# A change to a kernel

A Trainium2 kernel in Tile for eight cores. Each change is traced through the code before it is run; then its result is given, and at the end why.

## The inputs

From the reference program:

~~~python
kernel_name = 'mk_xattn_seq_d1_seqx_r4_59430a'
~~~

The reference program's inputs, by name, type and shape, before any split over the cores:

~~~text
x: bfloat16 [32, 128, 512]
ctx_2048: bfloat16 [32, 128, 512]
mask_1x1xSxS2_fc1: bfloat16 [1, 1, 128, 128]
mask_Bx1xSxS2_ff1: bfloat16 [32, 1, 128, 128]
L0_xattn_ln1_s: bfloat16 [512]
L0_xattn_ln1_b: bfloat16 [512]
L0_xattn_w_qkv: bfloat16 [512, 1536]
L0_xattn_b_qkv: bfloat16 [1536]
L0_xattn_w_ao: bfloat16 [512, 512]
L0_xattn_b_ao: bfloat16 [512]
L0_xattn_ln2_s: bfloat16 [512]
L0_xattn_ln2_b: bfloat16 [512]
L0_xattn_w_q: bfloat16 [512, 512]
L0_xattn_b_q: bfloat16 [512]
L0_xattn_w_kv: bfloat16 [512, 1024]
L0_xattn_b_kv: bfloat16 [1024]
L0_xattn_w_co: bfloat16 [512, 512]
L0_xattn_b_co: bfloat16 [512]
L0_xattn_ln3_s: bfloat16 [512]
L0_xattn_ln3_b: bfloat16 [512]
L0_xattn_w1: bfloat16 [512, 2048]
L0_xattn_b1: bfloat16 [2048]
L0_xattn_w2: bfloat16 [2048, 512]
L0_xattn_b2: bfloat16 [512]
~~~

## The kernel

This version passes the check below.

~~~python
import concourse.bass as bass
import concourse.tile as tile
from concourse import mybir
from concourse.masks import make_identity
from concourse.replica_groups import get_dma_mask_from_physical, logical_to_physical_core_id
F32 = mybir.dt.float32
BF = mybir.dt.bfloat16
A = mybir.AluOpType
AF = mybir.ActivationFunctionType
P = 128
H = 512
NH = 16
HD = 32
NB = 4
C4 = 4
EPS = 1e-5
SHIFT = 10000.0
INV = 1.0 / (HD ** 0.5)
SEQ = [('b', 0), ('b', 1), ('b', 2), ('b', 3), ('c', 0), ('c', 1), ('c', 2), ('d', (0,)), ('c', 3), ('d', (1,)), ('d', (2,)), ('d', (3,))]
PIECES = [[(0, H)], [(0, H)], [(0, H)], [(0, H // 2), (H // 2, H)]]
DMA_T = {('b', 2), ('d', 3), ('c', 3), ('b', 1), ('c', 2), ('b', 0), ('d', 1), ('b', 3), ('a', 3)}
MM_BANKS = 6
KEEP = 0.6
EVAC = 5.0
BIAS = {('dpre', (1, 2)): 5.9, ('mlp1', (1, 2)): -10.9, ('mlp1', (0, 1)): -17.6, ('cpre', 2): -129.4, ('dpre', (0, 1)): 2.8, ('mlp2', (2,)): 5.7,
        ('mlp2', (0, 1)): -4.1, ('load', 'sv'): -107.2, ('vec_table', 1): -41.5, ('enc_v', 1): -42.8, ('a', 3): -15.9, ('load', 'sq'): -55.6,
        ('enc_T', 0): -40.7, ('load', ('enc', 2)): -33.4, ('fold_bias', 'ao'): 3.1, ('enc_T', 2): 51.2, ('mlp2', (3,)): 6.3, ('dpre', (3,)): -0.4,
        ('load', 'ck'): -34.4, ('b_', 3): -6.0, ('a', 0): 37.9, ('load', 'sk'): -18.7, ('cpre', 0): 7.8, ('a', 1): 4.3,
        ('cpre', 1): -4.0, ('enc_v', 3): -9.3, ('mlp1', (1,)): 7.8, ('b_', 2): -2.2, ('enc_T', 1): 6.2, ('enc_k', 0): 18.1,
        ('c_', 1): 0.5, ('mlp1', (2,)): -9.0, ('c_', 3): -19.2, ('dpre', (2,)): 3.2, ('enc_k', 3): -5.2, ('c_', 2): -6.0,
        ('load', ('x', 1)): 8.8, ('enc_v', 2): -4.3, ('c_', 0): -5.2, ('fold_bias', 'co'): -13.3, ('enc_T', 3): -13.2, ('mlp1', (3,)): 20.0,
        ('enc_v', 0): -20.2, ('cpre', 3): 7.7, ('load', ('x', 2)): 3.8, ('enc_k', 1): 2.2, ('mlp2', (0,)): -13.7, ('load', ('enc', 0)): 2.3,
        ('load', ('enc', 1)): -4.3, ('a', 2): 2.1, ('b_', 0): 21.8, ('mlp1', (0,)): -26.8}
ENGINE = {('v', 0): 'DVE', ('enc_v', 1): 'ACT', ('sum', 'b_', 0): 'ACT', ('ke', 2): 'DVE', ('a', 2): 'ACT', ('q2e', 0): 'ACT',
        ('a', 0): 'ACT', ('b_', 2): 'DVE', ('ke', 1): 'DVE', ('b_', 0): 'ACT', ('d', 1): 'DVE', ('cpre', 0): 'ACT',
        ('v', 2): 'ACT', ('cpre', 3): 'ACT', ('xn', 'ln2_s', 2): 'ACT', ('v', 3): 'ACT', ('sum', 'b_', 3): 'ACT', ('sub', 'b_', 1): 1,
        ('xn', 'ln3_s', 0): 'ACT', ('sum', 'b_', 2): 'ACT', ('ke', 0): 'DVE', ('sub', 'c_', 2): 3, ('c_', 3): 'DVE', ('sub', 'b_', 3): 4,
        ('ke', 3): 'DVE', ('qe', 1): 'DVE', ('b_', 1): 'DVE', ('xn', 'ln3_s', 2): 'ACT', ('d', 3): 'ACT', ('enc_v', 0): 'DVE',
        ('sum', 'c_', 2): 'ACT', ('a', 1): 'DVE'}
_SH = ("core_a", "core_b", "hbm")
def input_shard_spec():
    return {
        "x": (_SH, None, None),
        "ctx_2048": (_SH, None, None),
        "mask_Bx1xSxS2_ff1": (_SH, None, None, None),
    }
ROWS = [[("L0_xattn_ln1_s", 4), ("L0_xattn_ln1_b", 4), ("L0_xattn_b_qkv", 12)],
        [("L0_xattn_ln2_s", 4), ("L0_xattn_ln2_b", 4), ("L0_xattn_ln3_s", 4), ("L0_xattn_ln3_b", 4), ("L0_xattn_b_q", 4),
         ("L0_xattn_b_kv", 8), ("L0_xattn_b1", 16)]]
class _Buf:
    def __init__(self, tag, bufs, make):
        self.tag, self.bufs, self.make = tag, bufs, make
        self.users, self.tile, self.given = [], None, False
class _Op:
    __slots__ = ("eng", "cost", "fn", "deps", "allocs", "prio", "start", "end", "left", "succ", "lat", "room")
class _Plan:
    def __init__(self):
        self.ops, self.last_w, self.readers = [], {}, {}
        self.tag = None
    def add(self, eng, cost, fn, rd=(), wr=(), after=(), lat=0.0):
        op = _Op()
        op.eng, op.cost, op.fn, op.prio, op.start, op.lat = eng, cost, fn, (BIAS.get(self.tag, 0.0), len(self.ops)), None, lat
        op.room = None
        deps, op.allocs = set(after), []
        for k in (*rd, *wr):
            b = k[0] if isinstance(k, tuple) and isinstance(k[0], _Buf) else k
            if isinstance(b, _Buf):
                if b not in op.allocs:
                    op.allocs.append(b)
                    b.users.append(op)
        for k in rd:
            deps.update(self.last_w.get(k, ()))
            self.readers.setdefault(k, []).append(op)
        for k in wr:
            deps.update(self.last_w.get(k, ()))
            deps.update(self.readers.pop(k, ()))
            self.last_w[k] = [op]
        deps.discard(op)
        op.deps = deps
        self.ops.append(op)
        return op
    def rank(self):
        waiting = {op: 0 for op in self.ops}
        for op in self.ops:
            for d in op.deps:
                waiting[d] += 1
        level = {op: 0.0 for op in self.ops}
        todo = [op for op in self.ops if not waiting[op]]
        while todo:
            op = todo.pop()
            level[op] += op.cost + (op.lat + 1.9 if op.lat else 0.0)
            op.prio = (-level[op] - op.prio[0] - (EVAC if op.eng != "PE" and any(b.tag == "mm" for b in op.allocs) else 0.0), op.prio[1])
            for d in op.deps:
                level[d] = max(level[d], level[op] + (0.2 if d.eng != op.eng else 0.0))
                waiting[d] -= 1
                if not waiting[d]:
                    todo.append(d)
    @staticmethod
    def room(banks, op):
        out = []
        for k, b in enumerate(banks):
            if b is None:
                out.append((0.0, k))
            elif all(u.start is not None for u in b.users):
                out.append((max(u.end + (0.0 if u.eng == op.eng else 0.2) for u in b.users), k))
        return sorted(out)
    def emit(self, filler):
        self.rank()
        free, given, order = {}, {}, []
        dma_free = 0.0
        banks = [None] * 8
        for op in self.ops:
            op.succ = []
        for op in self.ops:
            op.left = len(op.deps)
            for d in op.deps:
                d.succ.append(op)
        ready = [op for op in self.ops if not op.left]
        while ready:
            best = {}
            held = sum(b is not None and b.tag == "mm" and any(u.start is None for u in b.users) for b in banks)
            cap = 4 if any(len(op.allocs) > 3 and op.allocs[-1].tag == "S" for op in ready) else MM_BANKS
            for op in ready:
                t = free.get(op.eng, 0.0)
                blocked = False
                banks_wanted = 0
                for d in op.deps:
                    t = max(t, d.end if d.eng == op.eng else d.end + 0.2)
                for b in op.allocs:
                    if b.given:
                        continue
                    if not b.bufs:
                        banks_wanted += 1
                        if b.tag == "mm" and any(d.start is None for u in b.users for d in u.deps if d not in b.users):
                            blocked = True
                            break
                        continue
                    g = given.get(b.tag, [])
                    if len(g) >= b.bufs:
                        for u in g[-b.bufs].users:
                            if u.start is None:
                                blocked = True
                                break
                            t = max(t, u.end + (0.0 if u.eng == op.eng else 0.2))
                    if blocked:
                        break
                if blocked:
                    continue
                if banks_wanted:
                    room = self.room(banks, op)
                    if len(room) < banks_wanted or banks_wanted == 1 and held >= cap:
                        continue
                    t = max(t, room[banks_wanted - 1][0])
                best.setdefault(op.eng, []).append((t, op))
            assert best, "no operation can run"
            pick = None
            for eng, cand in best.items():
                t0 = max(min(t for t, _ in cand), free.get(eng, 0.0))
                t, op = min(((t, op) for t, op in cand if t <= t0 + 0.03), key=lambda c: c[1].prio)
                if pick is None or t < pick[0]:
                    pick = (t, op)
            t, op = pick
            new = [b for b in op.allocs if not b.given and not b.bufs]
            for b, (_, k) in zip(new, self.room(banks, op)):
                banks[k], b.bank = b, k
                op.room = _ if op.room is None else min(op.room, _)
            op.start = t
            free[op.eng] = t + op.cost
            op.end = t + op.cost
            if op.lat:
                dma_free = max(dma_free, t + 1.1) + op.lat
                op.end = dma_free + 0.95
            for b in op.allocs:
                if not b.given:
                    b.given = True
                    given.setdefault(b.tag, []).append(b)
            order.append(op)
            ready.remove(op)
            for n in op.succ:
                n.left -= 1
                if not n.left:
                    ready.append(n)
        assert len(order) == len(self.ops)
        order.sort(key=lambda o: o.start)
        idle = 0.0
        for op in order:
            if op.eng == "PE":
                if op.room is not None and op.start > 3.0:
                    n = int(KEEP * (op.start - max(idle, op.room)) / 0.27)
                    if n > 0:
                        filler([b for b in op.allocs if not b.bufs][0].bank, n)
                idle = op.end
            for b in op.allocs:
                b.tile = b.tile or (b.make() if b.bufs else b.make(b.bank))
            op.fn()
def kernel(tc, ins, outs):
    nc = tc.nc
    x_d, e_d = ins["x"], ins["ctx_2048"]
    W = {k[len("L0_xattn_"):]: v for k, v in ins.items() if k.startswith("L0_xattn_")}
    out_d = outs[0]
    import contextlib
    with contextlib.ExitStack() as es:
        const = es.enter_context(tc.tile_pool(name="const", bufs=1))
        work = es.enter_context(tc.tile_pool(name="work", bufs=2))
        psum = es.enter_context(tc.tile_pool(name="psum", bufs=1, space=bass.MemoryType.PSUM))
        plan = _Plan()
        add = plan.add
        COL = 0.53e-3
        def buf(tag, shape, dtype, bufs):
            return _Buf(tag, bufs, lambda: work.tile(shape, dtype, name=tag, bufs=bufs))
        def mm(shape=(P, H), dtype=F32):
            return _Buf("mm", 0, lambda k: psum.tile(list(shape), dtype, name=f"bank{k}"))
        ident = const.tile([P, P], BF, name="ident")
        mhalf = const.tile([P, 1], F32, name="mhalf")
        hund = const.tile([P, H], BF, name="hund")
        sv1 = [const.tile([P, NH, HD + 1], BF, name=f"sv{b}") for b in range(NB)]
        cv1 = [const.tile([P, NH, HD + 1], BF, name=f"cv{b}") for b in range(NB)]
        add("Pool", 0.6, lambda: make_identity(nc, ident[:]), wr=["ident"])
        add("Pool", 0.1, lambda: nc.gpsimd.memset(mhalf[:], -0.5), wr=["mhalf"])
        share = const.tile([P, H], BF, name="share")
        add("DVE", 0.6, lambda: nc.vector.memset(hund[:], 100.0), wr=["hund"])
        add("DVE", 0.6, lambda: nc.vector.memset(share[:], SHIFT / HD / 100.0), wr=["share"])
        primer = const.tile([P, 1], F32, name="primer")
        add("ACT", 1.5, lambda: nc.scalar.activation(out=primer[:], in_=hund[:, 0:1], func=AF.Exp, scale=-1.0), rd=["hund"], wr=["primer"])
        def ones():
            for t in (*sv1, *cv1):
                nc.vector.memset(t[:, :, HD:HD + 1], 1.0)
        add("DVE", 0.2, ones, wr=["ones"])
        def warm(bank=0, n=8):
            wps = psum.tile([P, H], F32, name=f"bank{bank}")
            for i in range(n):
                nc.tensor.matmul(wps[:], lhsT=hund[:, 0:P], rhs=hund[:], start=True, stop=True)
        add("PE", 3.4, warm, rd=["hund"])
        xt = const.tile([P, NB, H], BF, name="xt")
        enc = const.tile([P, NB, H], BF, name="enc")
        encT = const.tile([P, C4, NB, P], BF, name="encT")
        off = {}
        vrows = []
        for k, rows in enumerate(ROWS):
            n_rows = sum(n for _, n in rows)
            vrows.append((const.tile([n_rows, P], BF, name=f"vrow{k}"), const.tile([P, n_rows], F32, name=f"vcol{k}"), n_rows))
            r = 0
            for name, n in rows:
                off[name[len("L0_xattn_"):]] = (k, r)
                r += n
        def col(name, i, n=1):
            k, o = off[name]
            return vrows[k][1][:, o + i:o + i + n]
        def row_load(k, name, n, q):
            r = off[name[len("L0_xattn_"):]][1]
            q.dma_start(out=vrows[k][0][r:r + n, :], in_=ins[name].rearrange("(n p) -> n p", p=P))
        def load(mb, fn, key, eng="SP", cost=0.4, after=()):
            tag, plan.tag = plan.tag, ("load", key)
            add(eng, cost, fn, wr=[key], lat=mb * 3.15, after=after)
            plan.tag = tag
        late = []
        def x_load(b):
            load(0.125, lambda: nc.sync.dma_start(out=xt[:, b, :], in_=x_d[b]), ("x", b))
        x_load(0)
        for name, n in ROWS[0]:
            load(0.01, lambda name=name, n=n: row_load(0, name, n, nc.sync), name)
        w_t = {}
        def w_load(key, name, lo, c0, c1, kc, n):
            t = w_t.get(key)
            if t is None:
                t = w_t[key] = const.tile([P, kc, n], BF, name="w_" + key)
            src = W[name].rearrange("(c p) n -> p c n", p=P)
            return t, src
        def w_piece(key, name, lo=0, after=()):
            t, src = w_load(key, name, lo, 0, C4, C4, H)
            load(0.5, lambda: nc.sync.dma_start(out=t[:], in_=src[:, :, lo:lo + H]), key, after=after)
        def w1_piece(i, after=()):
            t, src = w_load("w1", "w1", 0, 0, C4, C4, 4 * H)
            load(0.5, lambda: nc.sync.dma_start(out=t[:, :, i * H:(i + 1) * H], in_=src[:, :, i * H:(i + 1) * H]), ("w1", i), after=after)
        def w2_piece(i, after=()):
            t, src = w_load("w2", "w2", 0, 0, C4, 16, H)
            load(0.5, lambda: nc.sync.dma_start(out=t[:, 4 * i:4 * i + 4, :], in_=src[:, 4 * i:4 * i + 4, :]), ("w2", i), after=after)
        for b in range(NB):
            load(0.125, lambda b=b: nc.sync.dma_start(out=enc[:, b, :], in_=e_d[b]), ("enc", b))
        w_piece("ck", "w_kv", 0)
        w_piece("sq", "w_qkv", 0)
        w_piece("sk", "w_qkv", H)
        x_load(1)
        w_piece("sv", "w_qkv", 2 * H)
        x_load(2)
        x_load(3)
        w_piece("cv", "w_kv", H)
        w_piece("ao", "w_ao")
        mself = const.tile([P, P], BF, name="mself")
        mcross = const.tile([P, NB, P], BF, name="mcross")
        bcast = {}
        def bcast_load(name):
            t = bcast[name] = const.tile([P, H], BF, name=name + "_bc")
            load(0.12, lambda: nc.gpsimd.dma_start(out=t[:], in_=W[name][:].unsqueeze(0).to_broadcast([P, H])), name + "_bc", "Pool", 0.6)
        bq = {n: const.tile([P, 4], F32, name=n + "_s") for n in ("b_qkv", "b_q")}
        def vec_table(k, bname):
            vrow, vcol, n_rows = vrows[k]
            t = mm((P, n_rows), BF)
            add("PE", 0.1, lambda: nc.tensor.transpose(t.tile[:], vrow[:], ident[0:n_rows, 0:n_rows]),
                rd=["ident"] + [name for name, _ in ROWS[k]], wr=[t])
            def fin():
                nc.vector.tensor_copy(vcol[:], t.tile[:])
                nc.vector.tensor_single_scalar(out=bq[bname][:], in_=col(bname, 0, 4), scalar=INV, op=A.mult)
            add("DVE", 0.3, fin, rd=[t], wr=[f"vcol{k}"])
        def layernorm_T(b, src, src_key, names, vk, dst, dst_key, dma, eng):
            mv, st, rs = buf("mv", [P, 2], F32, 4), buf("st", [P, 6], F32, 4), buf("rs", [P, 1], F32, 4)
            xn = buf("xn", [P, H], BF, 2)
            def stats():
                nc.vector.bn_stats(st.tile[:], src())
                nc.vector.bn_aggr(mv.tile[:], st.tile[:])
            add("DVE", 0.75, stats, rd=[src_key], wr=[st, mv])
            def rstd():
                nc.gpsimd.tensor_scalar(out=rs.tile[:], in0=mv.tile[:, 1:2], scalar1=EPS, scalar2=1.0, op0=A.add, op1=A.mult)
                nc.gpsimd.tensor_tensor(out=rs.tile[:], in0=rs.tile[:], in1=mhalf[:], op=A.pow)
            add("Pool", 0.75, rstd, rd=[mv, "mhalf"], wr=[rs])
            if ENGINE.get(("xn", names[0], b), "DVE") == "DVE":
                add("DVE", 0.33, lambda: nc.vector.tensor_scalar(out=xn.tile[:], in0=src(), scalar1=mv.tile[:, 0:1], scalar2=rs.tile[:],
                                                                 op0=A.subtract, op1=A.mult), rd=[src_key, mv, rs], wr=[xn])
            else:
                nb = buf("nb", [P, 1], F32, 4)
                add("Pool", 0.25, lambda: nc.gpsimd.tensor_scalar(out=nb.tile[:], in0=mv.tile[:, 0:1], scalar1=rs.tile[:], scalar2=-1.0,
                                                                 op0=A.mult, op1=A.mult), rd=[mv, rs], wr=[nb])
                add("ACT", 0.72, lambda: nc.scalar.activation(out=xn.tile[:], in_=src(), func=AF.Identity, bias=nb.tile[:], scale=rs.tile[:]),
                    rd=[src_key, rs, nb], wr=[xn])
            if dma:
                pt = buf("lnraw", [P, C4, P], BF, 2)
                add("SP", 1.15, lambda: nc.sync.dma_start_transpose(pt.tile[:], xn.tile[:]), rd=[xn], wr=[pt], lat=0.45)
            else:
                pt = mm((P, C4, P), BF)
                def tr():
                    for c in range(C4):
                        nc.tensor.transpose(pt.tile[:, c, :], xn.tile[:, c * P:(c + 1) * P], ident[:])
                add("PE", 4 * P * COL, tr, rd=[xn, "ident"], wr=[pt])
            def gb():
                for c in range(C4):
                    if eng == "DVE":
                        nc.vector.tensor_scalar(out=dst(c), in0=pt.tile[:, c, :], scalar1=col(names[0], c), scalar2=col(names[1], c),
                                                op0=A.mult, op1=A.add)
                    else:
                        nc.scalar.activation(out=dst(c), in_=pt.tile[:, c, :], func=AF.Identity, bias=col(names[1], c), scale=col(names[0], c))
            add(eng, 1.05 if eng == "DVE" else 1.4, gb, rd=[pt, vk], wr=[dst_key])
        def proj_T(out, w, w_key, lhs, lhs_keys, evac):
            ps = mm((P, C4, P))
            def mms():
                for j in range(4):
                    for c in range(C4):
                        nc.tensor.matmul(ps.tile[:, j, :], lhsT=w_t[w][:, c, j * P:(j + 1) * P], rhs=lhs(c), start=(c == 0), stop=(c == C4 - 1))
            add("PE", 16 * P * COL, mms, rd=[w, *lhs_keys], wr=[ps])
            if evac[0] == "q" and evac[3] == "DVE":
                def ev():
                    nc.vector.scalar_tensor_tensor(out=out.tile[:], in0=ps.tile[:], scalar=INV,
                                                   in1=bq[evac[1]][:].unsqueeze(2).to_broadcast([P, C4, P]), op0=A.mult, op1=A.add)
                add("DVE", 0.65, ev, rd=[ps, evac[2]], wr=[out])
            elif evac[3] == "DVE":
                add("DVE", 0.65, lambda: nc.vector.tensor_tensor(out=out.tile[:], in0=ps.tile[:], in1=col(evac[1], 4, 4).unsqueeze(2).to_broadcast([P, C4, P]),
                                                                 op=A.add), rd=[ps, evac[2]], wr=[out])
            else:
                def ev():
                    for j in range(4):
                        bias, scale = (bq[evac[1]][:, j:j + 1], INV) if evac[0] == "q" else (col(evac[1], 4 + j), 1.0)
                        nc.scalar.activation(out=out.tile[:, j, :], in_=ps.tile[:, j, :], func=AF.Identity, bias=bias, scale=scale)
                add("ACT", 1.0, ev, rd=[ps, evac[2]], wr=[out])
        def proj_V(dst, dst_key, w, lhs, lhs_keys, eng):
            ps = mm()
            def mms():
                for c in range(C4):
                    nc.tensor.matmul(ps.tile[:], lhsT=lhs(c), rhs=w_t[w][:, c, :], start=(c == 0), stop=(c == C4 - 1))
            add("PE", 4 * H * COL, mms, rd=[w, *lhs_keys], wr=[ps])
            def ev():
                src = ps.tile[:].rearrange("p (h d) -> p h d", d=HD)
                if eng == "ACT":
                    nc.scalar.copy(dst[:, :, 0:HD], src)
                else:
                    nc.vector.tensor_copy(dst[:, :, 0:HD], src)
            add(eng, 0.55, ev, rd=[ps, "ones"], wr=[dst_key])
        def fold_bias(name, dst, dst_key, bname, lo, w, b, vk):
            bvb = buf("bvb", [P, C4, P], BF, 1)
            add("DVE", 0.35, lambda: nc.vector.tensor_copy(bvb.tile[:], col(bname, lo, C4).unsqueeze(2).to_broadcast([P, C4, P])),
                rd=[vk], wr=[bvb])
            ps = mm()
            def mms():
                for c in range(C4):
                    nc.tensor.matmul(ps.tile[:], lhsT=bvb.tile[:, c, :], rhs=w_t[w][:, c, :], start=(c == 0), stop=(c == C4 - 1))
            add("PE", 4 * H * COL, mms, rd=[bvb, w], wr=[ps])
            add("DVE", 0.6, lambda: nc.vector.tensor_tensor(out=dst[:], in0=ps.tile[:], in1=bcast[b][:], op=A.add), rd=[ps, b + "_bc"], wr=[dst_key])
        table = {"exp": [], "gelu": [], "scores": []}
        def attention(qT, q_key, kT, k_keys, v1, v_key, mask, mask_key, w, dst, resid, dma):
            exp_after = table["gelu"]
            pool = {1: (0,), 2: (0, 2), 3: (0, 1, 2), 4: (0, 1, 2, 3)}[ENGINE.get(("sub", *plan.tag), 2)]
            S = [_Buf("S", 0, lambda k: psum.tile([P, 4, P], F32, name=f"bank{k}")) for g in range(4)]
            def scores():
                for g in range(4):
                    nc.tensor.matmul(S[g].tile[:].rearrange("p c k -> p (c k)"), lhsT=hund[32 * g:32 * g + 32, 0:P], rhs=share[32 * g:32 * g + 32, :],
                                     start=True, stop=False, tile_position=(32 * g, 0), skip_group_check=True)
                for c in range(4):
                    for g in range(4):
                        nc.tensor.matmul(S[g].tile[:, c, :], lhsT=qT(g, c), rhs=kT(g, c), start=False, stop=(c == 3),
                                         tile_position=(32 * g, 0), skip_group_check=True)
            table["scores"] = [add("PE", 0.8, scores, rd=["hund", "share", q_key, *k_keys], wr=S, after=table["scores"])]
            nm, mx = buf("nm", [P, 16], F32, 2), buf("mx", [P, 16], F32, 2)
            Pt, PT = buf("Pt", [P, 4, 4, P], BF, 2), buf("PT", [P, 4, 4, P], BF, 2)
            for g in range(4):
                T = buf("T", [P, 4, P], F32, 4)
                def masked(g=g, T=T):
                    for c in range(4):
                        hh = 4 * g + c
                        nc.vector.tensor_tensor_reduce(out=T.tile[:, c, :], in0=S[g].tile[:, c, :], in1=mask, op0=A.mult, op1=A.max,
                                                       scale=1.0, scalar=-3e38, accum_out=mx.tile[:, hh:hh + 1])
                    if g not in pool:
                        nc.vector.tensor_single_scalar(out=nm.tile[:, 4 * g:4 * g + 4], in_=mx.tile[:, 4 * g:4 * g + 4], scalar=-1.0, op=A.mult)
                add("DVE", 0.85 + 0.08 * (g not in pool), masked, rd=[S[g], mask_key], wr=[T, (mx, g), (nm, g)])
                if g in pool:
                    add("Pool", 1.0, lambda g=g, T=T: nc.gpsimd.tensor_tensor(
                        out=T.tile[:], in0=T.tile[:], in1=mx.tile[:, 4 * g:4 * g + 4].unsqueeze(2).to_broadcast([P, 4, P]), op=A.subtract),
                        rd=[(mx, g)], wr=[T])
                    e = add("ACT", 0.53 + (1.3 if exp_after and not table["exp"] else 0.0), lambda g=g, T=T: nc.scalar.activation(out=Pt.tile[:, g], in_=T.tile[:], func=AF.Exp, scale=1.0),
                            rd=[T], wr=[(Pt, g)], after=exp_after)
                else:
                    def ex(g=g, T=T):
                        for c in range(4):
                            hh = 4 * g + c
                            nc.scalar.activation(out=Pt.tile[:, g, c, :], in_=T.tile[:, c, :], func=AF.Exp, bias=nm.tile[:, hh:hh + 1], scale=1.0)
                    e = add("ACT", 1.18 + (1.3 if exp_after and not table["exp"] else 0.0), ex, rd=[T, (nm, g)], wr=[(Pt, g)], after=exp_after)
                table["exp"].append(e)
                if g % 2 == 1:
                    tr = add("SP", 1.15, lambda g=g: nc.sync.dma_start_transpose(PT.tile[:, g - 1:g + 1].rearrange("p g c q -> p (g c) q"),
                                                                           Pt.tile[:, g - 1:g + 1].rearrange("p g c q -> p (g c q)")),
                        rd=[(Pt, g - 1), (Pt, g)], wr=[(PT, g // 2)], lat=0.9)
                    if late:
                        late.pop(0)([tr])
            ctx = buf("ctx", [P, H], BF, 2)
            for gp in range(2):
                o, rec = mm((P, 8, HD + 1)), buf("rec", [P, 8], F32, 4)
                def pv(gp=gp, o=o):
                    for i in range(8):
                        g, c = 2 * gp + i // 4, i % 4
                        nc.tensor.matmul(o.tile[:, i, :], lhsT=PT.tile[:, g, c, :], rhs=v1[:, 4 * c + g, :], start=True, stop=True)
                add("PE", 0.4, pv, rd=[(PT, gp), v_key], wr=[o])
                def norm(gp=gp, o=o, rec=rec):
                    ctx_v = ctx.tile[:].rearrange("p (c g d) -> p g c d", c=4, g=4)
                    nc.vector.reciprocal(rec.tile[:], o.tile[:, :, HD])
                    nc.vector.tensor_tensor(out=ctx_v[:, 2 * gp:2 * gp + 2], in0=o.tile[:, :, 0:HD].rearrange("p (g c) d -> p g c d", g=2),
                                            in1=rec.tile[:].rearrange("p (g c) -> p g c", g=2).unsqueeze(3).to_broadcast([P, 2, 4, HD]), op=A.mult)
                add("DVE", 0.66, norm, rd=[o], wr=[(ctx, gp), rec])
            ctxT = buf("ctxT", [P, C4, P], BF, 2)
            if dma:
                add("SP", 1.15, lambda: nc.sync.dma_start_transpose(ctxT.tile[:], ctx.tile[:]), rd=[(ctx, 0), (ctx, 1)], wr=[ctxT], lat=0.45)
            else:
                pt = mm((P, C4, P), BF)
                def tr():
                    for c in range(C4):
                        nc.tensor.transpose(pt.tile[:, c, :], ctx.tile[:, c * P:(c + 1) * P], ident[:])
                add("PE", 4 * P * COL, tr, rd=[(ctx, 0), (ctx, 1), "ident"], wr=[pt])
                if on("ACT") == "ACT":
                    add("ACT", 0.5, lambda: nc.scalar.copy(ctxT.tile[:], pt.tile[:]), rd=[pt], wr=[ctxT])
                else:
                    add("DVE", 0.4, lambda: nc.vector.tensor_copy(ctxT.tile[:], pt.tile[:]), rd=[pt], wr=[ctxT])
            ps = mm()
            def mms():
                for c in range(C4):
                    nc.tensor.matmul(ps.tile[:], lhsT=ctxT.tile[:, c, :], rhs=w_t[w][:, c, :], start=(c == 0), stop=(c == C4 - 1))
            add("PE", 4 * H * COL, mms, rd=[ctxT, w], wr=[ps])
            if ENGINE.get(("sum", *plan.tag), "DVE") == "DVE":
                add("DVE", 0.62, lambda: nc.vector.tensor_tensor(out=dst.tile[:], in0=ps.tile[:], in1=resid.tile[:], op=A.add), rd=[ps, resid], wr=[dst])
            else:
                add("ACT", 0.6, lambda: nc.scalar.copy(dst.tile[:], ps.tile[:]), rd=[ps], wr=[dst])
                add("Pool", 1.1, lambda: nc.gpsimd.tensor_tensor(out=dst.tile[:], in0=dst.tile[:], in1=resid.tile[:], op=A.add), rd=[resid], wr=[dst])
        ckT = const.tile([P, C4, NB, P], BF, name="ckT")
        mine = const.tile([P, NB, H], BF, name="mine")
        every = const.tile([P, 7, NB * H], BF, name="every")
        bias_ao = const.tile([P, H], F32, name="bias_ao")
        bias_co = const.tile([P, H], F32, name="bias_co")
        qT, kT, xb, x1, q2, x2, lnT3, xb3 = ({} for _ in range(8))
        def enc_T(b):
            pt = mm((P, C4, P), BF)
            def tr():
                for c in range(C4):
                    nc.tensor.transpose(pt.tile[:, c, :], enc[:, b, c * P:(c + 1) * P], ident[:])
            add("PE", 0.45, tr, rd=[("enc", b), "ident"], wr=[pt])
            if b % 2:
                add("ACT", 0.5, lambda: nc.scalar.copy(encT[:, :, b, :], pt.tile[:]), rd=[pt], wr=[("encT", b)])
            else:
                add("DVE", 0.4, lambda: nc.vector.tensor_copy(encT[:, :, b, :], pt.tile[:]), rd=[pt], wr=[("encT", b)])
        def enc_k(j):
            ps = mm()
            def mms():
                for c in range(C4):
                    nc.tensor.matmul(ps.tile[:], lhsT=w_t["ck"][:, c, j * P:(j + 1) * P], rhs=encT[:, c].rearrange("p b t -> p (b t)"),
                                     start=(c == 0), stop=(c == C4 - 1))
            add("PE", 4 * H * COL, mms, rd=["ck"] + [("encT", b) for b in range(NB)], wr=[ps])
            add("ACT", 0.58, lambda: nc.scalar.activation(out=ckT[:, j].rearrange("p b t -> p (b t)"), in_=ps.tile[:], func=AF.Identity,
                                                          bias=col("b_kv", j), scale=1.0), rd=[ps, "vcol1"], wr=[("ckT", j)])
        def enc_v(b):
            proj_V(cv1[b], ("cv1", b), "cv", lambda c: encT[:, c, b, :], [("encT", b)], on("DVE"))
        def a(b):
            lnT = buf("lnT", [P, C4, P], BF, 3)
            layernorm_T(b, lambda: xt[:, b, :], ("x", b), ("ln1_s", "ln1_b"), "vcol0", lambda c: lnT.tile[:, c, :], lnT, ("a", b) in DMA_T, on("DVE" if b == 0 else "ACT"))
            keys = [lnT]
            qT[b], kT[b] = buf("qT", [P, C4, P], BF, 3), buf("kT", [P, C4, P], BF, 3)
            proj_T(qT[b], "sq", None, lambda c: lnT.tile[:, c, :], keys, ("q", "b_qkv", "vcol0", ENGINE.get(("qe", b), "DVE")))
            proj_T(kT[b], "sk", None, lambda c: lnT.tile[:, c, :], keys, ("k", "b_qkv", "vcol0", ENGINE.get(("ke", b), "ACT")))
            proj_V(sv1[b], ("sv1", b), "sv", lambda c: lnT.tile[:, c, :], keys, ENGINE.get(("v", b), "ACT"))
        def b_(b):
            xb[b] = buf("xb", [P, H], F32, 4)
            x1[b] = buf("x1", [P, H], F32, 5)
            add("Pool", 1.1, lambda: nc.gpsimd.tensor_tensor(out=xb[b].tile[:], in0=xt[:, b, :], in1=bias_ao[:], op=A.add),
                rd=[("x", b), "bias_ao"], wr=[xb[b]])
            sl = lambda t, g, c: t.tile[32 * g:32 * g + 32, c, :]
            attention(lambda g, c: sl(qT[b], g, c), qT[b], lambda g, c: sl(kT[b], g, c), [kT[b]], sv1[b], ("sv1", b),
                             mself[:], "mself", "ao", x1[b], xb[b], ("b", b) in DMA_T)
        def cpre(b):
            lnT = buf("lnT", [P, C4, P], BF, 3)
            layernorm_T(b, lambda: x1[b].tile[:], x1[b], ("ln2_s", "ln2_b"), "vcol1", lambda c: lnT.tile[:, c, :], lnT, ("q", b) in DMA_T, on("ACT"))
            q2[b] = buf("qT", [P, C4, P], BF, 3)
            proj_T(q2[b], "q", None, lambda c: lnT.tile[:, c, :], [lnT], ("q", "b_q", "vcol1", ENGINE.get(("q2e", b), "DVE")))
        def c_(b):
            r = buf("xb", [P, H], F32, 4)
            x2[b] = buf("x1", [P, H], F32, 5)
            add("Pool", 1.1, lambda: nc.gpsimd.tensor_tensor(out=r.tile[:], in0=x1[b].tile[:], in1=bias_co[:], op=A.add),
                rd=[x1[b], "bias_co"], wr=[r])
            k_keys = [("ckT", j) for j in range(4)]
            attention(lambda g, c: q2[b].tile[32 * g:32 * g + 32, c, :], q2[b], lambda g, c: ckT[32 * g:32 * g + 32, c, b, :], k_keys,
                          cv1[b], ("cv1", b), mcross[:, b, :], "mcross", "co", x2[b], r, ("c", b) in DMA_T)
        def dpre(g):
            n = len(g)
            lnT3[g] = buf(f"lnT3_{n}", [P, C4, n, P], BF, 2 if n == 1 else 1)
            for i, b in enumerate(g):
                layernorm_T(b, lambda b=b: x2[b].tile[:], x2[b], ("ln3_s", "ln3_b"), "vcol1", lambda c, i=i: lnT3[g].tile[:, c, i, :], (lnT3[g], i), ("d", b) in DMA_T, ENGINE.get(("d", b), "ACT"))
                xb3[b] = buf("xb", [P, H], F32, 4)
                if (g, b) == (SEQ[-1][1], g[-1]):
                    add("Pool", 1.2, lambda: nc.gpsimd.memset(every[0:1, 0, 0:1], 0.0), wr=["every"], after=[o for o in plan.ops if o.eng == "Pool"])
                add("Pool", 1.1, lambda b=b: nc.gpsimd.tensor_tensor(out=xb3[b].tile[:], in0=x2[b].tile[:], in1=bcast["b2"][:], op=A.add),
                    rd=[x2[b], "b2_bc", "every"], wr=[xb3[b]])
        hT = {}
        def mlp1(g):
            n = len(g)
            per = 4 // n
            hT[g] = buf(f"hT_{n}", [P, 16, n * P], BF, 2 if all(len(x[1]) == 1 for x in SEQ if x[0] == "d") else 1)
            gelus = []
            for jj in range(16 // per):
                ps = mm((P, per, n * P))
                def mms(ps=ps, jj=jj):
                    for k in range(per):
                        j = per * jj + k
                        for c in range(C4):
                            nc.tensor.matmul(ps.tile[:, k, :], lhsT=w_t["w1"][:, c, j * P:(j + 1) * P],
                                             rhs=lnT3[g].tile[:, c].rearrange("p b t -> p (b t)"), start=(c == 0), stop=(c == C4 - 1))
                add("PE", 4 * H * COL, mms, rd=[("w1", per * jj // 4)] + [(lnT3[g], i) for i in range(n)], wr=[ps])
                def gl(ps=ps, jj=jj):
                    for k in range(per):
                        j = per * jj + k
                        nc.scalar.activation(out=hT[g].tile[:, j, :], in_=ps.tile[:, k, :], func=AF.Gelu_apprx_tanh, bias=col("b1", j), scale=1.0)
                gelus.append(add("ACT", per * (0.15 + 0.1 * n) + (1.3 if jj == 0 else 0), gl, rd=[ps, "vcol1"],
                                 wr=[(hT[g], per * jj + k) for k in range(per)], after=table["exp"]))
            table["gelu"] = table["gelu"] + gelus if not table["exp"] else gelus
            table["exp"] = []
        def mlp2(g):
            last = ()
            for i, b in enumerate(g):
                for lo, hi in PIECES[b]:
                    n = hi - lo
                    ps = mm((P, n))
                    for q in range(4):
                        def mms(q=q, ps=ps, i=i, lo=lo, hi=hi):
                            for c in range(4 * q, 4 * q + 4):
                                nc.tensor.matmul(ps.tile[:], lhsT=hT[g].tile[:, c, i * P:(i + 1) * P], rhs=w_t["w2"][:, c, lo:hi], start=(c == 0), stop=(c == 15))
                        op = add("PE", 4 * n * COL, mms, rd=[("w2", q)] + [(hT[g], 4 * q + k) for k in range(4)], wr=[ps], after=last)
                    last = [op]
                    add("DVE", 0.1 + n * 1.04e-3, lambda b=b, ps=ps, lo=lo, hi=hi: nc.vector.tensor_tensor(
                        out=mine[:, b, lo:hi], in0=ps.tile[:], in1=xb3[b].tile[:, lo:hi], op=A.add), rd=[ps, xb3[b]], wr=[("mine", b, lo)])
        def stage(f, *args):
            plan.tag = (f.__name__, args[0])
            return f(*args)
        def on(default):
            return ENGINE.get(plan.tag, default)
        stage(vec_table, 0, "b_qkv")
        stage(a, 0)
        load(0.05, lambda: nc.gpsimd.dma_start(out=mself[:], in_=ins["mask_1x1xSxS2_fc1"][0, 0]), "mself", "Pool", 0.6)
        for name, n in ROWS[1]:
            load(0.01, lambda name=name, n=n: row_load(1, name, n, nc.gpsimd), name, "Pool", 0.55)
        bcast_load("b_ao")
        for b in range(NB):
            stage(enc_T, b)
        stage(vec_table, 1, "b_q")
        w_load("q", "w_q", 0, 0, C4, C4, H)
        w_load("co", "w_co", 0, 0, C4, C4, H)
        w_load("w1", "w1", 0, 0, C4, C4, 4 * H)
        w_load("w2", "w2", 0, 0, C4, 16, H)
        late.append(lambda t: w_piece("q", "w_q", 0, t))
        late.append(lambda t: w_piece("co", "w_co", 0, t))
        for i in range(4):
            late.append(lambda t, i=i: w1_piece(i, t))
        for i in range(4):
            late.append(lambda t, i=i: w2_piece(i, t))
        load(0.12, lambda: nc.gpsimd.dma_start(out=mcross[:], in_=ins["mask_Bx1xSxS2_ff1"].rearrange("b o q k -> q (b o) k")), "mcross", "Pool", 0.8)
        bcast_load("b_co")
        bcast_load("b2")
        stage(fold_bias, "ao", bias_ao, "bias_ao", "b_qkv", 8, "ao", "b_ao", "vcol0")
        crossed = False
        for name, arg in SEQ:
            if name == "b":
                if arg:
                    stage(a, arg)
                stage(b_, arg)
            elif name == "c":
                if not crossed:
                    crossed = True
                    for j in range(4):
                        stage(enc_k, j)
                    stage(fold_bias, "co", bias_co, "bias_co", "b_kv", 4, "co", "b_co", "vcol1")
                stage(enc_v, arg)
                stage(cpre, arg)
                stage(c_, arg)
            else:
                stage(dpre, arg)
                stage(mlp1, arg)
                stage(mlp2, arg)
        with tc.manual_schedule():
            plan.emit(warm)
        pieces = [(b, lo, hi) for b in range(NB) for lo, hi in PIECES[b]]
        with tc.collective(replica_groups=[list(range(8))], shared_outs=[every[:]], sems=len(pieces)) as cc:
            for arm in tc.SwitchCoreId([mybir.EngineType.Pool, mybir.EngineType.SP], n=128):
                me = arm.logical % 8
                root_phys = logical_to_physical_core_id(arm.logical - me)
                masks = {}
                for r in range(1, 8):
                    masks[r] = get_dma_mask_from_physical(logical_to_physical_core_id(arm.logical - me + r), root_phys)
                if me == 0:
                    cc.wait_entry_barrier(synchronizes=[every[:]])
                    for k, (b, lo, hi) in enumerate(pieces):
                        cc.wait_inc(cc.sems[k], sum(bin(m).count("1") for m in masks.values()), acquire=[every[:, :, b * H + lo:b * H + hi]])
                    for b, lo, hi in pieces:
                        if b == 0 or b == NB - 1:
                            for bb in range(NB - 1) if b == 0 else (b,):
                                nc.sync.dma_start(out=out_d[bb, :, lo:hi], in_=mine[:, bb, lo:hi])
                        nc.sync.dma_start(out=out_d[4 + b:32:4, :, lo:hi].rearrange("r p f -> p r f"), in_=every[:, :, b * H + lo:b * H + hi])
                else:
                    for k, (b, lo, hi) in enumerate(pieces):
                        cc.remote_dma(every[:, me - 1, b * H + lo:b * H + hi], mine[:, b, lo:hi], remote_sem=cc.sems[k],
                                      pid=root_phys % 8, routing_id=arm.pa.rid, dma_engine_mask=masks[me])
~~~

## The check

Each version is built for the chip and then run in the instruction-level simulator with its race detector on. The run must end, and the outputs must be finite and agree with the reference within bounds. A version can fail by a data race, a semaphore race, a deadlock, NaN or inf, wrong values, a read of memory that it has not written, or a refusal by the build. The simulator fills memory that was never written with NaN and refuses most reads of bytes that still belong to an earlier tile. Tile gives a tile its slot at its first write; tiles of one tag take their slots in the order in which the code first writes them, while other ready work may be reordered; a deadlock over slots is found when the kernel is built.

## Change 1, to the kernel above

~~~diff
--- before.py
+++ after.py
@@ -18,25 +18,24 @@
 INV = 1.0 / (HD ** 0.5)
 SEQ = [('b', 0), ('b', 1), ('b', 2), ('b', 3), ('c', 0), ('c', 1), ('c', 2), ('d', (0,)), ('c', 3), ('d', (1,)), ('d', (2,)), ('d', (3,))]
 PIECES = [[(0, H)], [(0, H)], [(0, H)], [(0, H // 2), (H // 2, H)]]
-DMA_T = {('b', 2), ('d', 3), ('c', 3), ('b', 1), ('c', 2), ('b', 0), ('d', 1), ('b', 3), ('a', 3)}
+DMA_T = {('b', 1), ('a', 3), ('c', 2), ('b', 0), ('q', 1), ('c', 0), ('c', 1)}
 MM_BANKS = 6
 KEEP = 0.6
 EVAC = 5.0
-BIAS = {('dpre', (1, 2)): 5.9, ('mlp1', (1, 2)): -10.9, ('mlp1', (0, 1)): -17.6, ('cpre', 2): -129.4, ('dpre', (0, 1)): 2.8, ('mlp2', (2,)): 5.7,
-        ('mlp2', (0, 1)): -4.1, ('load', 'sv'): -107.2, ('vec_table', 1): -41.5, ('enc_v', 1): -42.8, ('a', 3): -15.9, ('load', 'sq'): -55.6,
-        ('enc_T', 0): -40.7, ('load', ('enc', 2)): -33.4, ('fold_bias', 'ao'): 3.1, ('enc_T', 2): 51.2, ('mlp2', (3,)): 6.3, ('dpre', (3,)): -0.4,
-        ('load', 'ck'): -34.4, ('b_', 3): -6.0, ('a', 0): 37.9, ('load', 'sk'): -18.7, ('cpre', 0): 7.8, ('a', 1): 4.3,
-        ('cpre', 1): -4.0, ('enc_v', 3): -9.3, ('mlp1', (1,)): 7.8, ('b_', 2): -2.2, ('enc_T', 1): 6.2, ('enc_k', 0): 18.1,
-        ('c_', 1): 0.5, ('mlp1', (2,)): -9.0, ('c_', 3): -19.2, ('dpre', (2,)): 3.2, ('enc_k', 3): -5.2, ('c_', 2): -6.0,
-        ('load', ('x', 1)): 8.8, ('enc_v', 2): -4.3, ('c_', 0): -5.2, ('fold_bias', 'co'): -13.3, ('enc_T', 3): -13.2, ('mlp1', (3,)): 20.0,
-        ('enc_v', 0): -20.2, ('cpre', 3): 7.7, ('load', ('x', 2)): 3.8, ('enc_k', 1): 2.2, ('mlp2', (0,)): -13.7, ('load', ('enc', 0)): 2.3,
-        ('load', ('enc', 1)): -4.3, ('a', 2): 2.1, ('b_', 0): 21.8, ('mlp1', (0,)): -26.8}
-ENGINE = {('v', 0): 'DVE', ('enc_v', 1): 'ACT', ('sum', 'b_', 0): 'ACT', ('ke', 2): 'DVE', ('a', 2): 'ACT', ('q2e', 0): 'ACT',
-        ('a', 0): 'ACT', ('b_', 2): 'DVE', ('ke', 1): 'DVE', ('b_', 0): 'ACT', ('d', 1): 'DVE', ('cpre', 0): 'ACT',
-        ('v', 2): 'ACT', ('cpre', 3): 'ACT', ('xn', 'ln2_s', 2): 'ACT', ('v', 3): 'ACT', ('sum', 'b_', 3): 'ACT', ('sub', 'b_', 1): 1,
-        ('xn', 'ln3_s', 0): 'ACT', ('sum', 'b_', 2): 'ACT', ('ke', 0): 'DVE', ('sub', 'c_', 2): 3, ('c_', 3): 'DVE', ('sub', 'b_', 3): 4,
-        ('ke', 3): 'DVE', ('qe', 1): 'DVE', ('b_', 1): 'DVE', ('xn', 'ln3_s', 2): 'ACT', ('d', 3): 'ACT', ('enc_v', 0): 'DVE',
-        ('sum', 'c_', 2): 'ACT', ('a', 1): 'DVE'}
+BIAS = {('mlp2', (2, 3)): 28.0, ('b_', 0): 35.3, ('mlp2', (1, 2)): -23.0, ('mlp1', (1, 2)): 12.6, ('dpre', (1, 2)): -16.0, ('mlp1', (2, 3)): -25.1,
+        ('enc_v', 0): -49.8, ('dpre', (2, 3)): -6.0, ('dpre', (0, 1)): 13.1, ('mlp1', (0, 1)): 6.8, ('enc_T', 2): -13.0, ('load', ('enc', 3)): -50.6,
+        ('mlp1', (1,)): -52.2, ('load', ('x', 3)): -4.5, ('cpre', 0): 13.6, ('fold_bias', 'co'): -11.1, ('c_', 2): -4.3, ('c_', 3): -9.7,
+        ('enc_T', 1): -8.9, ('load', 'sv'): -12.0, ('enc_T', 0): -25.1, ('cpre', 3): -0.5, ('load', ('x', 1)): -1.4, ('load', ('enc', 1)): -11.3,
+        ('c_', 1): 9.8, ('dpre', (1,)): 34.9, ('load', 'sq'): -16.0, ('mlp1', (0,)): 14.9, ('mlp2', (0,)): -0.5, ('load', ('enc', 0)): 20.1,
+        ('load', 'ao'): 36.1, ('cpre', 1): 17.4, ('b_', 1): -6.5, ('mlp1', (3,)): 2.9, ('fold_bias', 'ao'): -10.9, ('dpre', (0,)): 19.0,
+        ('a', 0): -7.8, ('enc_k', 3): 24.6, ('cpre', 2): 1.5, ('mlp2', (2,)): -0.5, ('load', ('enc', 2)): -10.7, ('enc_v', 1): 1.0,
+        ('load', 'sk'): -17.5, ('enc_T', 3): 1.3, ('load', 'ck'): -2.2, ('enc_v', 2): 12.0, ('b_', 2): 4.1, ('mlp1', (2,)): 13.8,
+        ('enc_k', 2): 10.0, ('enc_v', 3): 3.6, ('enc_k', 0): -5.5}
+ENGINE = {('enc_v', 3): 'DVE', ('c_', 1): 'DVE', ('c_', 3): 'DVE', ('v', 1): 'ACT', ('c_', 0): 'DVE', ('cpre', 3): 'DVE',
+        ('b_', 3): 'ACT', ('cpre', 1): 'ACT', ('sub', 'b_', 3): 4, ('qe', 0): 'ACT', ('v', 3): 'DVE', ('ke', 1): 'ACT',
+        ('a', 3): 'DVE', ('sub', 'b_', 1): 4, ('q2e', 2): 'DVE', ('sub', 'c_', 2): 4, ('sum', 'c_', 3): 'ACT', ('sum', 'b_', 2): 'ACT',
+        ('xn', 'ln3_s', 3): 'ACT', ('a', 1): 'ACT', ('d', 3): 'ACT', ('a', 0): 'DVE', ('sum', 'c_', 2): 'ACT', ('xn', 'ln3_s', 0): 'ACT',
+        ('q2e', 3): 'ACT', ('d', 1): 'ACT', ('qe', 3): 'DVE', ('c_', 2): 'DVE', ('sub', 'b_', 0): 4, ('b_', 0): 'DVE'}
 _SH = ("core_a", "core_b", "hbm")
 def input_shard_spec():
     return {
@@ -289,9 +288,9 @@
         mself = const.tile([P, P], BF, name="mself")
         mcross = const.tile([P, NB, P], BF, name="mcross")
         bcast = {}
-        def bcast_load(name):
+        def bcast_load(name, lo=0):
             t = bcast[name] = const.tile([P, H], BF, name=name + "_bc")
-            load(0.12, lambda: nc.gpsimd.dma_start(out=t[:], in_=W[name][:].unsqueeze(0).to_broadcast([P, H])), name + "_bc", "Pool", 0.6)
+            load(0.12, lambda: nc.gpsimd.dma_start(out=t[:], in_=W[name][lo:lo + H].unsqueeze(0).to_broadcast([P, H])), name + "_bc", "Pool", 0.6)
         bq = {n: const.tile([P, 4], F32, name=n + "_s") for n in ("b_qkv", "b_q")}
         def vec_table(k, bname):
             vrow, vcol, n_rows = vrows[k]
@@ -360,29 +359,20 @@
                         bias, scale = (bq[evac[1]][:, j:j + 1], INV) if evac[0] == "q" else (col(evac[1], 4 + j), 1.0)
                         nc.scalar.activation(out=out.tile[:, j, :], in_=ps.tile[:, j, :], func=AF.Identity, bias=bias, scale=scale)
                 add("ACT", 1.0, ev, rd=[ps, evac[2]], wr=[out])
-        def proj_V(dst, dst_key, w, lhs, lhs_keys, eng):
+        def proj_V(dst, dst_key, w, lhs, lhs_keys, eng, bias):
             ps = mm()
             def mms():
                 for c in range(C4):
                     nc.tensor.matmul(ps.tile[:], lhsT=lhs(c), rhs=w_t[w][:, c, :], start=(c == 0), stop=(c == C4 - 1))
             add("PE", 4 * H * COL, mms, rd=[w, *lhs_keys], wr=[ps])
-            def ev():
-                src = ps.tile[:].rearrange("p (h d) -> p h d", d=HD)
-                if eng == "ACT":
-                    nc.scalar.copy(dst[:, :, 0:HD], src)
-                else:
-                    nc.vector.tensor_copy(dst[:, :, 0:HD], src)
-            add(eng, 0.55, ev, rd=[ps, "ones"], wr=[dst_key])
-        def fold_bias(name, dst, dst_key, bname, lo, w, b, vk):
-            bvb = buf("bvb", [P, C4, P], BF, 1)
-            add("DVE", 0.35, lambda: nc.vector.tensor_copy(bvb.tile[:], col(bname, lo, C4).unsqueeze(2).to_broadcast([P, C4, P])),
-                rd=[vk], wr=[bvb])
-            ps = mm()
-            def mms():
-                for c in range(C4):
-                    nc.tensor.matmul(ps.tile[:], lhsT=bvb.tile[:, c, :], rhs=w_t[w][:, c, :], start=(c == 0), stop=(c == C4 - 1))
-            add("PE", 4 * H * COL, mms, rd=[bvb, w], wr=[ps])
-            add("DVE", 0.6, lambda: nc.vector.tensor_tensor(out=dst[:], in0=ps.tile[:], in1=bcast[b][:], op=A.add), rd=[ps, b + "_bc"], wr=[dst_key])
+            split = lambda t: t[:].rearrange("p (h d) -> p h d", d=HD)
+            if eng == "ACT":
+                add("ACT", 0.55, lambda: nc.scalar.copy(dst[:, :, 0:HD], split(ps.tile)), rd=[ps, "ones"], wr=[dst_key])
+                add("Pool", 1.1, lambda: nc.gpsimd.tensor_tensor(out=dst[:, :, 0:HD], in0=dst[:, :, 0:HD], in1=split(bcast[bias]), op=A.add),
+                    rd=[bias + "_bc"], wr=[dst_key])
+            else:
+                add("DVE", 0.62, lambda: nc.vector.tensor_tensor(out=dst[:, :, 0:HD], in0=split(ps.tile), in1=split(bcast[bias]), op=A.add),
+                    rd=[ps, "ones", bias + "_bc"], wr=[dst_key])
         table = {"exp": [], "gelu": [], "scores": []}
         def attention(qT, q_key, kT, k_keys, v1, v_key, mask, mask_key, w, dst, resid, dma):
             exp_after = table["gelu"]
@@ -468,8 +458,6 @@
         ckT = const.tile([P, C4, NB, P], BF, name="ckT")
         mine = const.tile([P, NB, H], BF, name="mine")
         every = const.tile([P, 7, NB * H], BF, name="every")
-        bias_ao = const.tile([P, H], F32, name="bias_ao")
-        bias_co = const.tile([P, H], F32, name="bias_co")
         qT, kT, xb, x1, q2, x2, lnT3, xb3 = ({} for _ in range(8))
         def enc_T(b):
             pt = mm((P, C4, P), BF)
@@ -491,7 +479,7 @@
             add("ACT", 0.58, lambda: nc.scalar.activation(out=ckT[:, j].rearrange("p b t -> p (b t)"), in_=ps.tile[:], func=AF.Identity,
                                                           bias=col("b_kv", j), scale=1.0), rd=[ps, "vcol1"], wr=[("ckT", j)])
         def enc_v(b):
-            proj_V(cv1[b], ("cv1", b), "cv", lambda c: encT[:, c, b, :], [("encT", b)], on("DVE"))
+            proj_V(cv1[b], ("cv1", b), "cv", lambda c: encT[:, c, b, :], [("encT", b)], on("DVE"), "b_kv")
         def a(b):
             lnT = buf("lnT", [P, C4, P], BF, 3)
             layernorm_T(b, lambda: xt[:, b, :], ("x", b), ("ln1_s", "ln1_b"), "vcol0", lambda c: lnT.tile[:, c, :], lnT, ("a", b) in DMA_T, on("DVE" if b == 0 else "ACT"))
@@ -499,12 +487,12 @@
             qT[b], kT[b] = buf("qT", [P, C4, P], BF, 3), buf("kT", [P, C4, P], BF, 3)
             proj_T(qT[b], "sq", None, lambda c: lnT.tile[:, c, :], keys, ("q", "b_qkv", "vcol0", ENGINE.get(("qe", b), "DVE")))
             proj_T(kT[b], "sk", None, lambda c: lnT.tile[:, c, :], keys, ("k", "b_qkv", "vcol0", ENGINE.get(("ke", b), "ACT")))
-            proj_V(sv1[b], ("sv1", b), "sv", lambda c: lnT.tile[:, c, :], keys, ENGINE.get(("v", b), "ACT"))
+            proj_V(sv1[b], ("sv1", b), "sv", lambda c: lnT.tile[:, c, :], keys, ENGINE.get(("v", b), "ACT"), "b_qkv")
         def b_(b):
             xb[b] = buf("xb", [P, H], F32, 4)
             x1[b] = buf("x1", [P, H], F32, 5)
-            add("Pool", 1.1, lambda: nc.gpsimd.tensor_tensor(out=xb[b].tile[:], in0=xt[:, b, :], in1=bias_ao[:], op=A.add),
-                rd=[("x", b), "bias_ao"], wr=[xb[b]])
+            add("Pool", 1.1, lambda: nc.gpsimd.tensor_tensor(out=xb[b].tile[:], in0=xt[:, b, :], in1=bcast["b_ao"][:], op=A.add),
+                rd=[("x", b), "b_ao_bc"], wr=[xb[b]])
             sl = lambda t, g, c: t.tile[32 * g:32 * g + 32, c, :]
             attention(lambda g, c: sl(qT[b], g, c), qT[b], lambda g, c: sl(kT[b], g, c), [kT[b]], sv1[b], ("sv1", b),
                              mself[:], "mself", "ao", x1[b], xb[b], ("b", b) in DMA_T)
@@ -516,8 +504,8 @@
         def c_(b):
             r = buf("xb", [P, H], F32, 4)
             x2[b] = buf("x1", [P, H], F32, 5)
-            add("Pool", 1.1, lambda: nc.gpsimd.tensor_tensor(out=r.tile[:], in0=x1[b].tile[:], in1=bias_co[:], op=A.add),
-                rd=[x1[b], "bias_co"], wr=[r])
+            add("Pool", 1.1, lambda: nc.gpsimd.tensor_tensor(out=r.tile[:], in0=x1[b].tile[:], in1=bcast["b_co"][:], op=A.add),
+                rd=[x1[b], "b_co_bc"], wr=[r])
             k_keys = [("ckT", j) for j in range(4)]
             attention(lambda g, c: q2[b].tile[32 * g:32 * g + 32, c, :], q2[b], lambda g, c: ckT[32 * g:32 * g + 32, c, b, :], k_keys,
                           cv1[b], ("cv1", b), mcross[:, b, :], "mcross", "co", x2[b], r, ("c", b) in DMA_T)
@@ -578,6 +566,7 @@
         load(0.05, lambda: nc.gpsimd.dma_start(out=mself[:], in_=ins["mask_1x1xSxS2_fc1"][0, 0]), "mself", "Pool", 0.6)
         for name, n in ROWS[1]:
             load(0.01, lambda name=name, n=n: row_load(1, name, n, nc.gpsimd), name, "Pool", 0.55)
+        bcast_load("b_qkv", 2 * H)
         bcast_load("b_ao")
         for b in range(NB):
             stage(enc_T, b)
@@ -593,9 +582,9 @@
         for i in range(4):
             late.append(lambda t, i=i: w2_piece(i, t))
         load(0.12, lambda: nc.gpsimd.dma_start(out=mcross[:], in_=ins["mask_Bx1xSxS2_ff1"].rearrange("b o q k -> q (b o) k")), "mcross", "Pool", 0.8)
+        bcast_load("b_kv", H)
         bcast_load("b_co")
         bcast_load("b2")
-        stage(fold_bias, "ao", bias_ao, "bias_ao", "b_qkv", 8, "ao", "b_ao", "vcol0")
         crossed = False
         for name, arg in SEQ:
             if name == "b":
@@ -607,7 +596,6 @@
                     crossed = True
                     for j in range(4):
                         stage(enc_k, j)
-                    stage(fold_bias, "co", bias_co, "bias_co", "b_kv", 4, "co", "b_co", "vcol1")
                 stage(enc_v, arg)
                 stage(cpre, arg)
                 stage(c_, arg)
~~~

### Trace

1. The hunks in order.
- Constants: `DMA_T`, `BIAS` and `ENGINE` get new entries. `SEQ`, `PIECES`, `MM_BANKS`, `KEEP` and `EVAC` stay.
- `bcast_load(name, lo=0)` now slices `W[name][lo:lo + H]`. The tile is `[P, H]` BF in `const`, with key `name + "_bc"`.
- `proj_V` takes `bias`. It either does an ACT copy followed by a Pool add, or one DVE add from PSUM. `fold_bias` is deleted.
- `bias_ao` and `bias_co` (F32 `[P, H]`) are deleted, and `bvb` with them.
- `enc_v` passes "b_kv", and `a` passes "b_qkv".
- `b_` reads `bcast["b_ao"]`, and `c_` reads `bcast["b_co"]`.
- `bcast_load("b_qkv", 2 * H)` is added after the `ROWS[1]` loads, and `bcast_load("b_kv", H)` after the `mcross` load. Both `stage(fold_bias, ...)` calls go.

2. Constants. Do the new `ENGINE` values name legal engines? The `xn` entry ('xn', 'ln3_s', 3) is ACT, which takes the `nb` branch with `AF.Identity`. The "sub" values are all 4, and the dictionary in `attention` has a key 4, giving `(0, 1, 2, 3)`. With all four in the pool, `nm` is only named in `wr` and never read, because `ex` is not used. ('v', 0) has no entry now, so `a(0)` uses the default ACT. `BIAS` pairs such as ('mlp2', (2, 3)) match no tag, since `SEQ` holds only single `d` groups. These close.

3. `DMA_T` now holds ('q', 1), which `cpre` tests, along with ('a', 3), ('b', 0), ('b', 1) and three `c` entries. All transposes are issued from `nc.sync`, so there is one transposing stream. The Trainium skill's DMA page names corruption only between two streams. The destinations `lnraw` and `ctxT` are SBUF tiles of BF, a 2-byte dtype, with 128 partitions. This closes.

4. Arithmetic of moving the bias. Before, the value bias went through `w_ao` and was added to the residual. Now V itself gets the bias. Probabilities are divided by the sum taken from column `HD`, so adding a constant row to V adds that row to the normalised context, and `w_ao` then maps it as before. Column h*32+d of V pairs with `b_qkv[1024 + h*32 + d]` after `split`. For `b_kv` the slice is 512 to 1023. The ones column at index 32 is outside `0:HD` and keeps 1.0. The formula is right wherever the bias bytes are right.

5. Operand legality in `proj_V`. The ACT branch reads PSUM and writes BF into SBUF. The Pool add reads two SBUF tensors and writes SBUF, so GpSimd never touches PSUM. The DVE add has one PSUM input and one SBUF input. The shapes are `[P, 16, 32]` on all sides. The Pool add writes `dst_key`, so `last_w` orders it after the ACT copy, and `pv` reading `v_key` follows the Pool add. This closes.

6. Names. `bcast["b_qkv"]` is looked up inside lambdas run by `plan.emit`, after all `bcast_load` calls have run, so no key is missing. The tile names "b_qkv_bc" and "b_kv_bc" do not clash with "b_qkv_s". Space: 2 × 1 KiB is added, while 2 × 2 KiB plus `bvb` goes, so it shrinks.

7. Who writes the bytes of "b_qkv_bc" before the first read? The calls that build the plan run in this order: `stage(vec_table, 0, "b_qkv")`, `stage(a, 0)`, the `mself` load, the seven `ROWS[1]` loads, then `bcast_load("b_qkv", 2 * H)`. So `a(0)` registers its `proj_V` first. Its second op is `add("Pool", 1.1, ..., rd=[bias + "_bc"], wr=[dst_key])`.

In `add`, a read does `deps.update(self.last_w.get(k, ()))`. For "b_qkv_bc" `last_w` is empty at that point, so the Pool add depends only on the ACT copy through `("sv1", 0)`. It also joins `self.readers["b_qkv_bc"]`.

8. Could the later load still be ordered before it? `bcast_load` calls `load`, which adds the op with `wr=[key]`. For a write, `add` does `deps.update(self.readers.pop(k, ()))`, so the load takes the Pool add of batch 0 as a dependency. The plan therefore orders the load after that read.

In `emit`, the load starts with `left` above 0 and becomes ready only once the Pool add has been picked. Both run on "Pool", so its start is at least the end of the add. `order.sort(key=lambda o: o.start)` keeps that order, and `op.fn()` writes the add into the program before `dma_start`. No `BIAS` or cost value can invert a dependency.

9. Does another instruction write those bytes first? The tile comes from `const.tile([P, H], BF, name=name + "_bc")`, and the only writer is the one `dma_start` in `bcast_load`. No memset touches it. Tile derives its waits from the order in which code is issued, so the DMA becomes a write after the read. The add for `sv1[0]` thus consumes bytes never written, or a tile without a slot yet. The simulator fills such memory with NaN.

10. The other batches and tables. `a(1)` to `a(3)` are staged in the `SEQ` loop after the load, so their reads find `last_w` set. "b_kv_bc" is loaded before the loop and first read in `enc_v`. "b_ao_bc" and "b_co_bc" are loaded before `b_` and `c_`. `vec_table(0)` names only `ROWS[0]` keys, loaded earlier. These close.

11. The waits lost with `fold_bias`: `b_` and `c_` no longer wait for the folded tiles, and they read only the broadcast ones. "ao" and "co" are still read by the output projections under their keys. `late` still has 10 entries against 16 transpose pops.

12. Weighing. The fault of steps 7 to 9 is certain on every schedule, because the plan's own dependency puts the read first. No other fault was found. The Pool add for batch 0 meets unwritten `b_qkv_bc` before any value can spread to an output, so the forecast is a read of never-written memory, with NaN as the other face of the same fault.

Verdict before the run: it reads memory that it has not written, or goes out of bounds (chance of passing: 3 in 100).

### Result

The version read memory that it had not written, or went out of bounds.

~~~text
concourse.bass_interp.WorkerFailure: Worker process crashed during simulation: 1 (exit code 1), 2 (exit code 1), 3 (exit code 1), 4 (exit code 1), 5 (exit code 1), 6 (exit code 1), 7 (exit code 1), 8 (exit code 1)
Worker 1 raised RuntimeError: Attempt to read data for sbuf tensor b_qkv_bc_136 (id: 39) accessed memory that's uninitialized
(The other workers' errors are in this exception's `raised`, and on stderr.)
~~~

## Trying a fix

Steps 7 to 9 found this: `b_qkv_bc_136` is the tile of `bcast_load("b_qkv", 2 * H)`, planned after `stage(a, 0)`, whose `proj_V` reads it. The load must be planned first. Moving it suffices; every other broadcast load already precedes its readers.

~~~diff
--- before.py
+++ after.py
@@ -563,9 +563,9 @@
             return ENGINE.get(plan.tag, default)
         stage(vec_table, 0, "b_qkv")
+        bcast_load("b_qkv", 2 * H)
         stage(a, 0)
         load(0.05, lambda: nc.gpsimd.dma_start(out=mself[:], in_=ins["mask_1x1xSxS2_fc1"][0, 0]), "mself", "Pool", 0.6)
         for name, n in ROWS[1]:
             load(0.01, lambda name=name, n=n: row_load(1, name, n, nc.gpsimd), name, "Pool", 0.55)
-        bcast_load("b_qkv", 2 * H)
         bcast_load("b_ao")
         for b in range(NB):
~~~

With the load registered first, `last_w` holds it when `proj_V` of `a(0)` is planned, so the Pool add depends on the DMA and Tile sees a read after a write. No tile or space is added. The list schedule shifts, so bank assignment or a fault hidden behind this early read could still show; the plan's other dependencies and its bank rules are unchanged, which makes that unlikely. Chance of passing: 90 in 100.

The patched version passed the check.

The run confirms that loading `b_qkv_bc` before `stage(a, 0)` removes the fault, and that the new plan hides no second fault from this check; the patched version was not run on a chip. The patch cures the fault and gives up no part of the change. The added earlier call and the removal of the later one were tested only together.

## Why change 1 failed

The rule comes from the code: `_Plan` takes dependencies from registration order, so a read registered before its only writer is scheduled ahead of it, whatever the priorities.

Before the change, the evacuation in `proj_V` read only `ps` and "ones", both registered earlier, so `stage(a, 0)` needed no broadcast tile. On a chip (not run) the failing version's instruction order would add leftover SBUF bytes to batch 0's values, so the fault is not only the checker's.

The trace in hindsight. The forecast before the first run was right. Steps 7 and 8 decided it: an empty `last_w` for the read, then the load placed behind that read. Step 9 left open "bytes never written, or a tile without a slot yet"; the message says uninitialized.

Three side statements are false. Step 2 speaks of "The `xn` entry ('xn', 'ln3_s', 3)", but `ENGINE` has two, the other being ('xn', 'ln3_s', 0), also ACT. Step 10 says `vec_table(0)` "names only `ROWS[0]` keys", but its `rd` also starts with "ident", which is registered earlier. Step 7 calls the Pool add the second op of `proj_V`, but it is the third, after the PE matmuls and the ACT copy. None of these touches the finding, and the patched version passed with the load moved and nothing else in the program changed. The recounts of seven `ROWS[1]` loads, 10 `late` entries and 16 transposes that may pop one hold; under `if late` only the first 10 in plan order do.

To carry over. When a change makes an existing stage read a newly loaded tile in a plan that derives dependencies from registration order, check that the load is registered before the first stage that reads its key, since a later load is made to wait for that read.
